# A change to a kernel

A Trainium2 kernel in raw Bass. Each change is traced through the code before it is run; then its result is given, and at the end why.

## The inputs

From the reference program:

~~~python
kernel_name = 'mk_adj_preln_d2_adj_r2_c309c0'
_drawn_inputs = setup_inputs
def setup_inputs(seed: int=0):
    np.random.seed(seed)
    _w = jnp.asarray
    def _rec_inputs():
        import jax
        import jax.numpy as jnp
        _gk = jax.random.key(seed)
        x = -0.000929 + 1 * jax.random.normal(jax.random.fold_in(_gk, 1), (8192, 128), jnp.float32)
        _a = jax.random.bernoulli(jax.random.fold_in(_gk, 2), 0.000976562, (8192, 8192))
        adj = _a.astype(jnp.int32)
        return (x, adj)
    x, adj = _rec_inputs()
    def _L0_gnn_setup():
        import jax, jax.numpy as jnp
        import numpy as np
        N = 4096
        IN_F = 128
        N_HID = 64
        OUT_F = 128
        NEG = -9000000000000000.0
        def _xavier(key, shape, gain=1.414):
            fan_in, fan_out = shape
            a = gain * np.sqrt(6.0 / (fan_in + fan_out))
            return jax.random.uniform(key, shape, jnp.float32, -a, a)
        key = jax.random.key(seed)
        k_h, k_adj, k_ws, k_wt, k_wc = jax.random.split(key, 5)
        h = jax.random.normal(k_h, (N, IN_F), dtype=jnp.float32)
        adj = jax.random.randint(k_adj, (N, N), 0, 2, dtype=jnp.int32)
        Ws = _xavier(k_ws, (IN_F, N_HID))
        Wt = _xavier(k_wt, (IN_F, N_HID))
        Wc = _xavier(k_wc, (IN_F, OUT_F))
        return {'h': h, 'adj': adj, 'Ws': Ws, 'Wt': Wt, 'Wc': Wc}
    _L0_gnn_all = _L0_gnn_setup()
    _L0_gnn_in = {k: v for k, v in _L0_gnn_all.items() if k in ('Ws', 'Wt', 'Wc')}
    del _L0_gnn_all
    def _L1_gnn_setup():
        import jax, jax.numpy as jnp
        import numpy as np
        N = 4096
        IN_F = 128
        OUT_F = 128
        ALPHA = 0.2
        NEG_INF = -9000000000000000.0
        key = jax.random.key(seed)
        k1, k2, k3, k4 = jax.random.split(key, 4)
        h = jax.random.normal(k1, (N, IN_F), dtype=jnp.float32)
        adj = jax.random.randint(k2, (N, N), 0, 2, dtype=jnp.int32)
        W = jax.random.normal(k3, (IN_F, OUT_F), dtype=jnp.float32) * (1.0 / np.sqrt(IN_F))
        limit = 1.414 * np.sqrt(6.0 / (2 * OUT_F + 1))
        a = jax.random.uniform(k4, (2 * OUT_F, 1), dtype=jnp.float32, minval=-limit, maxval=limit)
        return {'h': h, 'adj': adj, 'W': W, 'a': a}
    _L1_gnn_all = _L1_gnn_setup()
    _L1_gnn_in = {k: v for k, v in _L1_gnn_all.items() if k in ('W', 'a')}
    del _L1_gnn_all
    return {'x': x, 'adj': adj, 'L0_gnn_Ws': _L0_gnn_in['Ws'], 'L0_gnn_Wt': _L0_gnn_in['Wt'], 'L0_gnn_Wc': _L0_gnn_in['Wc'], 'L1_gnn_W': _L1_gnn_in['W'], 'L1_gnn_a': _L1_gnn_in['a']}
def setup_inputs(seed=0):
    import zlib
    import numpy as np
    out = dict(_drawn_inputs(seed))
    spreads = {}
    factors = {}
    for name, (base, spread) in spreads.items():
        noise = np.random.default_rng([zlib.crc32(name.encode()), seed]).standard_normal(out[name].shape)
        drawn = base * np.exp(spread * noise) if base else spread * noise
        out[name] = jnp.asarray(drawn.astype(out[name].dtype))
    for name, factor in factors.items():
        out[name] = (out[name] * factor).astype(out[name].dtype)
    return out
~~~

## The kernel

This version passes the check below. Parts that the changes do not touch are left out, as marked.

~~~python
import math
from contextlib import ExitStack
import concourse.bass as bass
from concourse import mybir
F32 = mybir.dt.float32
F16 = mybir.dt.float16
BF16 = mybir.dt.bfloat16
I32 = mybir.dt.int32
ALU = mybir.AluOpType
ACT = mybir.ActivationFunctionType
AX_X = mybir.AxisListType.X
P = 128
D = 128
NHID = 64
STEPS = 8
LAG = 10
PRE = 16.0
SCORE = PRE * PRE
OFF = float(2 ** 53)
LOWEST = -3.0e38
SLOPE = 0.2
EPS = 1e-5
S2_LIMIT = 4.5
S1_LIMIT = 2.0 ** 20
W_LIMIT = 4.0
BD = 32.0
GATE = 2.0 ** 100
VW = D + 1
MASK_ON_ACT = ((0, 2), ())
def gnn_kernel(nc, x, adj, adjT, Ws, Wt, Wc, W1, a1, out, x_mid):
    N = x.shape[0]
    TILES = N // P
    CW = N // STEPS
    MW = 2 * CW
    MCH = N // MW
    GW = 4 * P
    GROUPS = N // GW
    assert CW == 2 * GW and TILES % 4 == 0 and D == P
    with ExitStack() as ctx:
        def sb(name, shape, dt):
            return ctx.enter_context(nc.sbuf_tensor(name, shape, dt))
        def pb(name, shape, dt):
            return ctx.enter_context(nc.psum_tensor(name, shape, dt))
        def sem(name):
            return ctx.enter_context(nc.semaphore(name))
        arena = sb("arena", [P, 6 * N], F32)
        def part(start, words, dt=F32):
            view = arena[:, start:start + words]
            return view if dt == F32 else view.bitcast(dt)
        z = part(0, 2 * N).rearrange("p (b n) -> p b n", b=2)
        adj_sb = part(2 * N, N, I32).rearrange("p (j n) -> p j n", j=MCH)
        off_sb = part(3 * N, N // 4, BF16).rearrange("p (b n) -> p b n", b=2)
        vals = part(3 * N + N // 4, N, F16).rearrange("p (t v) -> p t v", v=2 * D)
        QK = 4 * N + N // 4
        qk = part(QK, 3 * N // 2, F16).rearrange("p (k n) -> p k n", k=3)
        q_hi, q_lo, k_hl = qk[:, 0, :], qk[:, 1, :], qk[:, 2, :]
        s_row = part(QK, N)
        p_hi = part(5 * N + 3 * N // 4, N // 8, F16).rearrange("p (r n) -> p r n", r=4)
        p_lo = part(5 * N + 7 * N // 8, N // 8, F16).rearrange("p (r n) -> p r n", r=4)
        x_all = part(N, N).rearrange("p (t d) -> p t d", d=D)
        h_sb = part(0, 2 * GW).rearrange("p (b n) -> p b n", b=2)
        hT_sb = part(2 * GW, 2 * GW).rearrange("p (b n) -> p b n", b=2)
        prod = part(4 * GW, 16 * VW).rearrange("p (b k i v) -> p b k i v", b=2, k=2, v=VW)
        CH = 2 * CW
        pos = part(0, 2 * CH, F16).rearrange("p (r h n) -> p r h n", r=4, h=2)
        neg = part(2 * CH, 2 * CH, F16).rearrange("p (r h n) -> p r h n", r=4, h=2)
        adjT_sb = part(N, 4 * CH, I32).rearrange("p (r h n) -> p r h n", r=4, h=2)
        wv = part(2 * N, TILES * 2 * VW, F16).rearrange("p (t k l v) -> p t k l v", k=2, l=2, v=VW)
        tot = part(2 * N + TILES * 2 * VW, STEPS * VW).rearrange("p (n v) -> p n v", v=VW)
        assert 2 * N + TILES * 2 * VW + STEPS * VW <= QK and 4 * CH == N
        gate = part(QK + N, CH, BF16).rearrange("p (r h n) -> p r h n", r=2, h=2)
        edge = part(QK + N + CH, CH, F16).rearrange("p (r h n) -> p r h n", r=2, h=2)
        x8 = part(5 * N + 3 * N // 4, STEPS * D).rearrange("p (n d) -> p n d", d=D)
        y8 = part(5 * N + 7 * N // 8, STEPS * D).rearrange("p (n d) -> p n d", d=D)
        x_t = sb("x_t", [P, 2, D], F32)
        y_t = sb("y_t", [P, 2, D], F32)
        u_t = sb("u_t", [P, 4, D], F32)
        ident = sb("ident", [P, P], F32)
        w_sb = sb("w_sb", [P, 3, P], F32)
        a_sb = sb("a_sb", [P, 2], F32)
        a_rep = sb("a_rep", [P, 2, P], F32)
        wa_rep = sb("wa_rep", [P, 2, P], F32)
        ones = sb("ones", [P, 1], F32)
        zeros = sb("zeros", [P, P], F16)
        cols = sb("cols", [P, TILES // 4, 9], F32)
        s_pm = sb("s_pm", [P, 4, TILES], F32)
        bounds = sb("bounds", [P, P], F32)
        top = sb("top", [P, 16], F32)
        rep = sb("rep", [P, 2, P], F32)
        mean_v = sb("mean_v", [P, D], F32)
        abc = sb("abc", [P, 6, TILES], F32)
        fin = sb("fin", [P, 4, STEPS], F32)
        edge_ok = sb("edge_ok", [P, 1], I32)
        s1_all = sb("s1_all", [P, TILES], F32)
        s1_cur = sb("s1_cur", [P, 2, 2], F32)
        mx = sb("mx", [P, STEPS], F32)
        row_max = sb("row_max", [P, 1], F32)
        neg_max = sb("neg_max", [P, 2], F32)
        sums = sb("sums", [P, 2, STEPS], F32)
        inv = sb("inv", [P, 2], F32)
        stat = sb("stat", [P, 4, 6], F32)
        mv4 = sb("mv4", [P, 4, 2], F32)
        mv = sb("mv", [P, TILES, 2], F32)
        rstd = sb("rstd", [P, 4, TILES], F32)
        ps = pb("ps", [P, 8, GW], F32)
        sc_ps = ps[:, 0:4, :].rearrange("p (b h) n -> p b (h n)", b=2)
        tr_ps = ps[:, 4:6, :]
        ac_ps = ps[:, 6:8, :]
        aux_ps = sc_ps[:, 0, :]
        v_ps = [ac_ps[:, b, :] for b in range(2)]
        adj_in = [sem(f"adj_in{j}") for j in range(MCH)]
        mask_ready = [sem(f"mask_ready{j}") for j in range(MCH)]
        sc_ready = sem("sc_ready")
        masked = sem("masked")
        max_ready = sem("max_ready")
        s1_ready = sem("s1_ready")
        slope_ready = sem("slope_ready")
        leaky_done = sem("leaky_done")
        exp_done = sem("exp_done")
        tr_ready = sem("tr_ready")
        hi_done = sem("hi_done")
        lo_done = sem("lo_done")
        pv_done = sem("pv_done")
        elu_in = sem("elu_in")
        elu_exp = sem("elu_exp")
        y_ready = sem("y_ready")
        x_in = [sem(f"x_in{b}") for b in range(2)]
        y_out = [sem(f"y_out{b}") for b in range(2)]
        dve_chain = sem("dve_chain")
        settled = sem("settled")
        w_in = sem("w_in")
        xall_in = sem("xall_in")
        ident0 = sem("ident0")
        ident_ready = sem("ident_ready")
        var_ready = sem("var_ready")
        std_ready = sem("std_ready")
        rstd_ready = sem("rstd_ready")
        h_ready = sem("h_ready")
        hT_ps_ready = sem("hT_ps_ready")
        hT_ready = sem("hT_ready")
        proj_ready = sem("proj_ready")
        proj_hi = sem("proj_hi")
        proj_lo = sem("proj_lo")
        wT_ps = sem("wT_ps")
        wT_ready = sem("wT_ready")
        wa_ps = sem("wa_ps")
        wa_ready = sem("wa_ready")
        consts = sem("consts")
        exp_ready = sem("exp_ready")
        prod_ready = sem("prod_ready")
        lengths_ready = sem("lengths_ready")
        bounds_ready = sem("bounds_ready")
        bounds_T = sem("bounds_T")
        rep_ready = sem("rep_ready")
        top_ps = sem("top_ps")
        decided = sem("decided")
        arg_ready = sem("arg_ready")
        ac_ready = sem("ac_ready")
        adjT_in = [sem(f"adjT_in{i}") for i in range(4)]
        edge_done = sem("edge_done")
        gate_done = sem("gate_done")
        pos_done = sem("pos_done")
        neg_done = sem("neg_done")
        pair_used = sem("pair_used")
        acc_done = sem("acc_done")
        part_done = sem("part_done")
        bank_free = sem("bank_free")
        fin_ready = sem("fin_ready")
        h8_ready = sem("h8_ready")
        h8_exp = sem("h8_exp")
        y8_ready = sem("y8_ready")
        x8_in = sem("x8_in")
        y8_out = sem("y8_out")
        act_settled = sem("act_settled")
        pool_settled = sem("pool_settled")
        pool_chain = sem("pool_chain")
        def wait(eng, s, value):
            if not (isinstance(value, int) and value <= 0):
                eng.wait_ge(s, value)
        def pipeline(eng, step):
            for t in range(4):
                for c in range(STEPS):
                    step(t, t % 2, c)
            with eng.Fori(4, TILES - 3, 2) as t:
                for b in range(2):
                    for c in range(STEPS):
                        step(t + b if b else t, b, c)
            for t in range(TILES - 2, TILES + 2):
                for c in range(STEPS if t <= TILES else 6):
                    step(t, t % 2, c)
        def within(t, lo, hi):
            return not isinstance(t, int) or lo <= t < hi
        def front_tile(t):
            return within(t, 0, TILES)
        def back(t, b, q):
            d = 1 if q >= 4 else 2
            return d, (b + d) % 2, (q - 4) % GROUPS, within(t, d, TILES + d)
        PREP = TILES // 4
        NGRP = 4
        PAIRS = TILES // 2
        GPS = PAIRS // 4
        def sweeps(eng, group, at_end, halfway=None):
            def sweep(j, first, last):
                with eng.Fori(1, GPS // 2) as g:
                    group(j, g)
                if halfway and not first:
                    halfway(j)
                with eng.Fori(GPS // 2, GPS) as g:
                    group(j, g)
                if not last:
                    group(j + 1, 0)
                at_end(j)
            group(0, 0)
            sweep(0, True, False)
            with eng.Fori(1, STEPS - 1) as j:
                sweep(j, False, False)
            sweep(STEPS - 1, False, True)
        def by_choice(eng, edge_products, row_pipeline):
            eng.wait_ge(decided, 1)
            ok = eng.value_load(edge_ok[0:1, 0:1], min_val=0, max_val=1)
            with eng.If(ok != 0):
                edge_products()
            with eng.Else():
                row_pipeline()
        block = ctx.enter_context(nc.Block())
# ... lines 226 to 234 left out
            def load_rows(src):
                for q in range(4):
                    n = TILES // 4
                    sp.dma_start(x_all[:, q * n:(q + 1) * n, :],
                                 src[q * n * P:(q + 1) * n * P, :].rearrange("(t p) d -> p t d", p=P)
                                 ).then_inc(xall_in, 16)
# ... lines 241 to 243 left out
                def tile_io(t, b, load_adj=True, load_x=True, store=True):
                    tau = t + base
                    if load_adj:
                        for j in range(MCH):
                            wait(sp, mask_ready[j], tau)
                            sp.dma_start(adj_sb[:, j, :],
                                         adj[bass.ts(t, P), j * MW:(j + 1) * MW]).then_inc(adj_in[j], 16)
                    wait(sp, y_ready, tau - 2)
                    if load_x:
                        sp.dma_start(x_t[:, 1 - b, :], src[bass.ts(t - 1, P), :]).then_inc(x_in[1 - b], 16)
                    if store:
                        sp.dma_start(dst[bass.ts(t - 3, P), :], y_t[:, 1 - b, :]).then_inc(y_out[1 - b], 16)
# ... lines 256 to 267 left out
            def load_group(j, g):
                for i in range(4):
                    wait(sp, edge_done, j * PAIRS + g * 4 + (i - 3))
                    rows = adjT[bass.ts(g * 4 + i, 2 * P), bass.ts(j, CW)]
                    sp.dma_start(adjT_sb[:, i, :, :], rows.rearrange("(h p) n -> p h n", p=P)
                                 ).then_inc(adjT_in[i], 16)
            def edge_products():
                load_group(0, 0)
                with sp.Fori(1, GPS) as g:
                    load_group(0, g)
                with sp.Fori(1, STEPS) as j:
                    with sp.Fori(0, GPS) as g:
                        load_group(j, g)
# ... lines 281 to 287 left out
        def _(pool):
# ... lines 289 to 295 left out
            CHAIN = 6
            def finish(j):
                rows = bass.ts(j, CW)
                def chained(i, ins):
                    ins.then_inc(pool_chain, 1)
                    pool.wait_ge(pool_chain, j * CHAIN + (i + 1))
                    pool.sem_inc(pool_settled, 1)
# ... lines 303 to 325 left out
            def edge_products():
                finish(0)
                with pool.Fori(1, STEPS) as j:
                    finish(j)
                pool.wait_ge(y8_out, 16 * STEPS)
# ... lines 331 to 334 left out
            def transpose_h(G, b, base):
                pe.wait_ge(h_ready, G + base + 1)
                wait(pe, hT_ready, G + base - 1)
                for i in range(NGRP):
                    last = nc.tensor.transpose(tr_ps[:, b, i * P:(i + 1) * P],
                                               h_sb[:, b, i * P:(i + 1) * P], ident[:, :])
                last.then_inc(hT_ps_ready, 1)
# ... lines 342 to 369 left out
            def prepare(mode):
                base = mode * PREP
                transpose_h(0, 0, base)
                transpose_h(1, 1, base)
                for b in range(2):
                    project(b, b, base, mode)
                    transpose_h(b + 2, b, base)
                with pe.Fori(2, PREP - 3, 2) as G:
                    for b in range(2):
                        project(G + b if b else G, b, base, mode)
                        transpose_h(G + b + 2, b, base)
                project(PREP - 2, 0, base, mode)
                project(PREP - 1, 1, base, mode)
            def scores(t, s, c):
                wait(pe, masked, s - 1)
                q = bass.ts(t, P)
                for n, part in enumerate((q_hi, q_lo)):
                    for i in range(2):
                        col = c * CW + i * GW
                        last = nc.tensor.matmul(sc_ps[:, c % 2, i * GW:(i + 1) * GW], part[:, q],
                                                k_hl[:, col:col + GW], start=(n == 0), stop=(n == 1))
                last.then_inc(sc_ready, 1)
# ... lines 392 to 469 left out
            def edge_products():
                with pe.Fori(0, STEPS) as j:
                    group(j, 0, True, False)
                    with pe.Fori(1, GPS - 1) as g:
                        group(j, g, False, False)
                    group(j, GPS - 1, False, True)
            def row_pipeline():
                prepare(2)
                pe.wait_ge(proj_lo, 3 * PREP)
                pipeline(pe, layer_steps(1))
# ... lines 480 to 482 left out
            def make_h(G, b, base):
                wait(act, hT_ps_ready, G + base - 1)
                for i in range(NGRP):
                    tile = G * NGRP + i
                    last = nc.scalar.activation(h_sb[:, b, i * P:(i + 1) * P], x_all[:, tile, :], ACT.Relu,
                                                bias=rstd[:, 3, bass.ds(tile, 1)],
                                                scale=rstd[:, 2, bass.ds(tile, 1)])
                last.then_inc(h_ready, 1)
            def read_scores(G, b, base):
                act.wait_ge(proj_ready, G + base + 1)
                if not isinstance(G, int) or G >= 2:
                    act.wait_ge(proj_lo, G + base - 1)
                nc.scalar.activation(s_row[:, bass.ts(G, GW)], sc_ps[:, b, 0:GW], ACT.Copy)
                s2 = sc_ps[:, b, GW:GW + 8].rearrange("p (i k) -> p i k", k=2)[:, :, 1]
                nc.scalar.activation(prod[:, b, 0, :, D], s2, ACT.Exp, bias=math.log(BD), scale=1.0)
                nc.scalar.activation(prod[:, b, 1, :, D], s2, ACT.Exp, bias=math.log(BD), scale=SLOPE
                                     ).then_inc(exp_ready, 1)
            def high_weighted(G, b, base):
                act.wait_ge(prod_ready, G + 1)
                for k in range(2):
                    last = nc.scalar.activation(wv[:, bass.ts(G, NGRP), k, 0, :], prod[:, b, k, :, :], ACT.Copy)
                last.then_inc(proj_hi, 1)
            def high_parts(G, b, base, mode):
                act.wait_ge(proj_ready, G + base + 1)
                cols = bass.ts(G, GW)
                if mode == 0:
                    nc.scalar.activation(q_hi[:, cols], sc_ps[:, b, 0:GW], ACT.Copy, scale=PRE)
                    nc.scalar.activation(k_hl[:, cols], sc_ps[:, b, GW:2 * GW], ACT.Copy, scale=PRE)
                else:
                    nc.scalar.activation(s_row[:, cols], sc_ps[:, b, 0:GW], ACT.Copy)
                nc.scalar.activation(vals[:, bass.ts(G, NGRP), 0:D],
                                     v_ps[b].rearrange("p (i d) -> p i d", d=D), ACT.Copy).then_inc(proj_hi, 1)
            def prepare(mode):
                base = mode * PREP
                if mode < 2:
                    act.wait_ge(var_ready, mode + 1)
                    nc.scalar.activation(rstd[:, 0, :], rstd[:, 1, :], ACT.Sqrt).then_inc(std_ready, 1)
                    act.wait_ge(rstd_ready, mode + 1)
                make_h(0, 0, base)
                make_h(1, 1, base)
                def group(G, b, more):
                    if mode == 1:
                        read_scores(G, b, base)
                    else:
                        high_parts(G, b, base, mode)
                    if more:
                        make_h(G + 2, b, base)
                    if mode == 1:
                        high_weighted(G, b, base)
                group(0, 0, True)
                group(1, 1, True)
                with act.Fori(2, PREP - 3, 2) as G:
                    for b in range(2):
                        group(G + b if b else G, b, True)
                group(PREP - 2, 0, False)
                group(PREP - 1, 1, False)
            def mask(tau, j):
                act.wait_ge(adj_in[j], 16 * (tau + 1))
                wait(act, masked, tau * STEPS + (2 * j - 2))
                nc.scalar.activation(off_sb[:, j % 2, :], adj_sb[:, j, :], ACT.Relu, bias=OFF, scale=-OFF
                                     ).then_inc(mask_ready[j], 1)
            def slope(t, b, c):
                if c == 0:
                    act.wait_ge(s1_ready, t + 1)
                act.wait_ge(tr_ready, (t + TILES) * GROUPS + (2 * c - 2 * GROUPS + 2))
                cols = slice(c * CW, (c + 1) * CW)
                nc.scalar.activation(z[:, b, cols], s_row[:, cols], ACT.Identity, bias=s1_cur[:, b, 1:2],
                                     scale=SLOPE).then_inc(slope_ready, 1)
# ... lines 551 to 587 left out
            def layer_rows(layer):
                if 0 in MASK_ON_ACT[layer]:
                    mask(layer * TILES, 0)
                if layer == 1:
                    act.wait_ge(proj_hi, 3 * PREP)
                    slope(0, 0, 0)
                pipeline(act, layer_steps(layer))
            def settle():
                act.sem_inc(act_settled, 1)
            def gates(j, g):
                for i in range(4):
                    wait(act, pos_done, j * PAIRS + g * 4 + (i - 1))
                    settle()
                    for h in range(2):
                        last = nc.scalar.activation(gate[:, i % 2, h, :], s_row[:, bass.ts(j, CW)], ACT.Relu,
                                                    bias=abc[:, 2, bass.ts(g * 8 + (2 * i + h), 1)], scale=GATE)
                    last.then_inc(gate_done, 1)
            def positive_part(j):
                if not isinstance(j, int) or j:
                    act.wait_ge(y8_ready, j)
                for n in range(STEPS):
                    if n < STEPS - 1:
                        act.wait_ge(acc_done, j * (STEPS - 1) + (n + 1))
                    else:
                        act.wait_ge(pair_used, j * PAIRS + PAIRS)
                    settle()
                    nc.scalar.activation(tot[:, n, :], ps[:, n, 0:VW], ACT.Copy,
                                         scale=abc[:, 0, bass.ts(j * STEPS + n, 1)]).then_inc(part_done, 1)
            def exp_h(j):
                act.wait_ge(h8_ready, j)
                settle()
                nc.scalar.activation(tot[:, :, 0:D], y8[:, :, :], ACT.Exp).then_inc(h8_exp, 1)
            def edge_products():
                act.wait_ge(arg_ready, 1)
                nc.scalar.activation(abc[:, 0:2, :], abc[:, 3:5, :], ACT.Exp).then_inc(ac_ready, 1)
                act.wait_ge(ac_ready, 1)
                sweeps(act, gates, positive_part, exp_h)
                exp_h(STEPS)
            def row_pipeline():
                prepare(2)
                layer_rows(1)
# ... lines 629 to 637 left out
        def _(dve):
            links = [0]
            def settle():
                dve.sem_inc(settled, 1)
            def statistics(layer):
                dve.wait_ge(xall_in, 64 * (layer + 1))
                with dve.Fori(0, PREP) as r:
                    for i in range(4):
                        nc.vector.bn_stats(stat[:, i, :], x_all[:, r * 4 + i, :]).then_inc(dve_chain, 1)
                    dve.wait_ge(dve_chain, r * 9 + (links[0] + 4))
                    settle()
                    for i in range(4):
                        nc.vector.bn_aggr(mv4[:, i, :], stat[:, i, :]).then_inc(dve_chain, 1)
                    dve.wait_ge(dve_chain, r * 9 + (links[0] + 8))
                    nc.vector.tensor_copy(mv[:, bass.ts(r, 4), :], mv4[:, :, :]).then_inc(dve_chain, 1)
                links[0] += 9 * PREP
                dve.wait_ge(dve_chain, links[0])
                nc.vector.tensor_scalar(rstd[:, 1, :], mv[:, :, 1], EPS, None, ALU.add).then_inc(var_ready, 1)
                dve.wait_ge(std_ready, layer + 1)
                link(nc.vector.reciprocal(rstd[:, 2, :], rstd[:, 0, :]))
                link(nc.vector.tensor_tensor(rstd[:, 3, :], rstd[:, 2, :], rstd[:, 2, :], ALU.mult))
                link(nc.vector.tensor_tensor(rstd[:, 3, :], rstd[:, 3, :], rstd[:, 1, :], ALU.mult))
                link(nc.vector.tensor_scalar(rstd[:, 3, :], rstd[:, 3, :], -0.5, 1.5, ALU.mult, ALU.add))
                link(nc.vector.tensor_tensor(rstd[:, 2, :], rstd[:, 2, :], rstd[:, 3, :], ALU.mult))
                nc.vector.scalar_tensor_tensor(rstd[:, 3, :], mv[:, :, 0], -1.0, rstd[:, 2, :],
                                               ALU.mult, ALU.mult).then_inc(rstd_ready, 1)
            def link(ins):
                links[0] += 1
                ins.then_inc(dve_chain, 1)
                dve.wait_ge(dve_chain, links[0])
            def copy_hT(G, b, base):
                dve.wait_ge(hT_ps_ready, G + base + 1)
                wait(dve, proj_ready, G + base - 1)
                nc.vector.tensor_copy(hT_sb[:, b, :], tr_ps[:, b, :]).then_inc(hT_ready, 1)
# ... lines 672 to 685 left out
            def weighted(G, b, base):
                dve.wait_ge(exp_ready, G + 1)
                v = v_ps[b].rearrange("p (i d) -> p i d", d=D)
                for k in range(2):
                    nc.vector.tensor_tensor(prod[:, b, k, :, 0:D], v,
                                            prod[:, b, k, :, D:D + 1].to_broadcast([P, NGRP, D]), ALU.mult)
                nc.vector.tensor_copy(cols[:, bass.ts(G, 1), :].rearrange("p o c -> p (o c)"),
                                      sc_ps[:, b, GW:GW + 9]).then_inc(prod_ready, 1)
            def low_weighted(G, b, base):
                dve.wait_ge(proj_hi, G + base + 1)
                for k in range(2):
                    last = nc.vector.tensor_tensor(wv[:, bass.ts(G, NGRP), k, 1, :], prod[:, b, k, :, :],
                                                   wv[:, bass.ts(G, NGRP), k, 0, :], ALU.subtract)
                last.then_inc(proj_lo, 1)
            def prepare(mode):
                base = mode * PREP
                copy_hT(0, 0, base)
                copy_hT(1, 1, base)
                def group(G, b, more):
                    if mode == 1:
                        weighted(G, b, base)
                    else:
                        low_parts(G, b, base, mode)
                    if more:
                        copy_hT(G + 2, b, base)
                    if mode == 1:
                        low_weighted(G, b, base)
                with dve.Fori(0, PREP - 3, 2) as G:
                    for b in range(2):
                        group(G + b if b else G, b, True)
                group(PREP - 2, 0, False)
                group(PREP - 1, 1, False)
            def mask(tau, j):
                dve.wait_ge(adj_in[j], 16 * (tau + 1))
                nc.vector.tensor_scalar(off_sb[:, j % 2, :], adj_sb[:, j, :], 0.0, OFF, ALU.is_le, ALU.mult
                                        ).then_inc(mask_ready[j], 1)
            def layer_steps(layer):
                base = layer * TILES
                n_max = 1
                n_fin = 3 if layer == 0 else 5
                start = links[0]
                def chained(t, done_before, ins):
                    ins.then_inc(dve_chain, 1)
                    dve.wait_ge(dve_chain, t * (n_max + n_fin) + (start - 2 * n_fin + done_before + 1))
                def maximum(t, b):
                    tau = t + base
                    off = n_fin if not isinstance(t, int) or t >= 2 else (2 - t) * n_fin
                    dve.wait_ge(masked, tau * STEPS + STEPS)
                    wait(dve, exp_done, tau * STEPS - STEPS)
                    chained(t, off, nc.vector.reduce_max(row_max[:, 0:1], mx[:, :], AX_X))
                    nc.vector.tensor_scalar(neg_max[:, b:b + 1], row_max[:, 0:1],
                                            -1.0 / SCORE if layer == 0 else -1.0, None, ALU.mult
                                            ).then_inc(max_ready, 1)
                def own_s1(t, b):
                    nc.vector.tensor_copy(s1_cur[:, b, 0:1], s1_all[:, bass.ds(t, 1)])
                    nc.vector.tensor_scalar(s1_cur[:, b, 1:2], s1_all[:, bass.ds(t, 1)], SLOPE, None, ALU.mult
                                            ).then_inc(s1_ready, 1)
                def finish(t, b):
                    tau = t + base
                    off = -n_max * max(0, t - TILES) if isinstance(t, int) else 0
                    dve.wait_ge(pv_done, tau * GROUPS - GROUPS)
                    chained(t, off, nc.vector.reduce_sum(inv[:, 0:1], sums[:, b, :], AX_X))
                    chained(t, off + 1, nc.vector.reciprocal(inv[:, 1:2], inv[:, 0:1]))
                    hi, lo = ac_ps[:, b, 0:D], ac_ps[:, b, D:2 * D]
                    even = tau - b - 2
                    if layer == 0:
                        dve.wait_ge(x_in[b], even * 8 + 16)
                        chained(t, off + 2, nc.vector.scalar_tensor_tensor(u_t[:, 0, :], lo, inv[:, 1:2], x_t[:, b, :],
                                                                           ALU.mult, ALU.add))
                        wait(dve, y_out[b], even * 8)
                        nc.vector.scalar_tensor_tensor(y_t[:, b, :], hi, inv[:, 1:2], u_t[:, 0, :],
                                                       ALU.mult, ALU.add).then_inc(y_ready, 1)
                    else:
                        chained(t, off + 2, nc.vector.tensor_scalar(u_t[:, 0, :], lo, inv[:, 1:2], None, ALU.mult))
                        chained(t, off + 3, nc.vector.scalar_tensor_tensor(u_t[:, 1, :], hi, inv[:, 1:2], u_t[:, 0, :],
                                                                           ALU.mult, ALU.add))
                        nc.vector.tensor_scalar(u_t[:, 2, :], u_t[:, 1, :], 0.0, None, ALU.min).then_inc(elu_in, 1)
                def elu(t, b):
                    tau = t + base
                    off = -n_max * max(0, t - TILES) if isinstance(t, int) else 0
                    even = tau - b - 2
                    dve.wait_ge(x_in[b], even * 8 + 16)
                    chained(t, off + 4, nc.vector.scalar_tensor_tensor(u_t[:, 0, :], u_t[:, 1, :], 0.0, x_t[:, b, :],
                                                                       ALU.max, ALU.add))
                    dve.wait_ge(elu_exp, t - 1)
                    wait(dve, y_out[b], even * 8)
                    nc.vector.scalar_tensor_tensor(y_t[:, b, :], u_t[:, 3, :], -1.0, u_t[:, 0, :],
                                                   ALU.add, ALU.add).then_inc(y_ready, 1)
                def step(t, b, c):
                    tau = t + base
                    s = tau * STEPS + c
                    if c == 3 and within(t, 2, TILES + 2):
                        finish(t, b)
                    if layer == 1 and c == 5 and within(t, 2, TILES + 2):
                        elu(t, b)
                    for i in range(2):
                        q = 2 * c + i
                        g = tau * GROUPS + (q - 2 * LAG)
                        if back(t, b, q)[3]:
                            dve.wait_ge(hi_done, g + 1)
                            wait(dve, pv_done, g - 3)
                            nc.vector.tensor_tensor(p_lo[:, q % 4, :], tr_ps[:, i, :], p_hi[:, q % 4, :],
                                                    ALU.subtract).then_inc(lo_done, 1)
                        if i == 0 and front_tile(t):
                            j = c // 2
                            if c % 2 == 0:
                                dve.wait_ge(mask_ready[j], tau + 1)
                            if not isinstance(tau, int) or tau >= 2:
                                dve.wait_ge(tr_ready, tau * GROUPS + (2 * c - 2 * GROUPS + 2))
                            cols = slice(c * CW, (c + 1) * CW)
                            if layer == 0:
                                dve.wait_ge(sc_ready, s + 1)
                                given = sc_ps[:, c % 2, :]
                            else:
                                given = z[:, b, cols]
                                if c == 0:
                                    dve.wait_ge(s1_ready, t + 1)
                                dve.wait_ge(slope_ready, t * STEPS + (c + 1))
                                nc.vector.scalar_tensor_tensor(given, s_row[:, cols], s1_cur[:, b, 0:1], given,
                                                               ALU.add, ALU.max).then_inc(leaky_done, 1)
                                dve.wait_ge(leaky_done, t * STEPS + (c + 1))
                            settle()
                            nc.vector.tensor_tensor_reduce(
                                out=z[:, b, cols], in0=given, in1=off_sb[:, j % 2, (c % 2) * CW:(c % 2 + 1) * CW],
                                scale=1.0, scalar=LOWEST, op0=ALU.subtract, op1=ALU.max,
                                accum_out=mx[:, c:c + 1]).then_inc(masked, 1)
                    if c % 2 == 1:
                        j = ((c + 1) // 2) % MCH
                        if j not in MASK_ON_ACT[layer]:
                            if j and front_tile(t):
                                mask(tau, j)
                            if not j and within(t, 0, TILES - 1):
                                mask(tau + 1, j)
                    if layer == 1 and c == STEPS - 2 and within(t, 0, TILES - 1):
                        own_s1(t + 1, 1 - b)
                    if c == STEPS - 1 and front_tile(t):
                        maximum(t, b)
                if layer == 1:
                    own_s1(0, 0)
                pipeline(dve, step)
                links[0] = start + TILES * (n_max + n_fin)
            def layer_rows(layer):
                dve.wait_ge(proj_hi, PREP * (1 if layer == 0 else 3))
                dve.wait_ge(proj_lo, PREP * (1 if layer == 0 else 3))
                if 0 not in MASK_ON_ACT[layer]:
                    mask(layer * TILES, 0)
                layer_steps(layer)
            def decide():
                dve.wait_ge(proj_lo, 2 * PREP)
                dve.wait_ge(consts, 3)
                dve.wait_ge(lengths_ready, 1)
                for k in range(2):
                    s = cols[:, :, 0:8].rearrange("p g (i k) -> p g i k", k=2)[:, :, :, 1 - k]
                    nc.vector.tensor_copy(s_pm[:, 2 * k, :].rearrange("p (g i) -> p g i", i=NGRP), s)
                    link(nc.vector.tensor_scalar(s_pm[:, 2 * k + 1, :].rearrange("p (g i) -> p g i", i=NGRP), s,
                                                 -1.0, None, ALU.mult))
                nc.vector.reduce_max(bounds[:, 0:4], s_pm[:, :, :], AX_X).then_inc(bounds_ready, 1)
                link(nc.vector.reduce_sum(top[:, 15:16], cols[:, :, 8], AX_X))
                nc.vector.tensor_copy(rep[:, 1, :], top[:, 15:16].to_broadcast([P, P]))
                dve.wait_ge(bounds_T, 1)
                link(nc.vector.reduce_max(top[:, 14:15], aux_ps[:, 0:P], AX_X))
                nc.vector.tensor_copy(rep[:, 0, :], top[:, 14:15].to_broadcast([P, P])).then_inc(rep_ready, 1)
                dve.wait_ge(top_ps, 1)
                nc.vector.tensor_scalar(mean_v[:, :], aux_ps[:, 2 * P:3 * P], 1.0 / N, None, ALU.mult)
                link(nc.vector.tensor_copy(top[:, 0:8], aux_ps[:, P:P + 8]))
                nc.vector.tensor_scalar(top[:, 8:10], top[:, 0:2], 1.0 / S2_LIMIT, None, ALU.mult)
                nc.vector.tensor_scalar(top[:, 10:12], top[:, 2:4], 1.0 / S1_LIMIT, None, ALU.mult)
                link(nc.vector.tensor_scalar(top[:, 12:13], top[:, 4:5], 1.0 / W_LIMIT, None, ALU.mult))
                link(nc.vector.reduce_max(top[:, 13:14], top[:, 8:13], AX_X))
                nc.vector.tensor_scalar(edge_ok[:, :], top[:, 13:14], 1.0, None, ALU.is_le).then_inc(decided, 1)
            def edges(i, j, g):
                dve.wait_ge(adjT_in[i], j * (16 * GPS) + g * 16 + 16)
                wait(dve, neg_done, j * PAIRS + g * 4 + (i - 1))
                nc.vector.tensor_scalar(edge[:, i % 2, :, :], adjT_sb[:, i, :, :], 0.0, None, ALU.is_gt
                                        ).then_inc(edge_done, 1)
            def positive(i, j, g):
                pair = j * PAIRS + g * 4
                dve.wait_ge(edge_done, pair + (i + 1))
                dve.wait_ge(gate_done, pair + (i + 1))
                wait(dve, pair_used, pair + (i - 3))
                nc.vector.tensor_tensor(pos[:, i, :, :], edge[:, i % 2, :, :], gate[:, i % 2, :, :], ALU.min
                                        ).then_inc(pos_done, 1)
            def negative(i, j, g):
                dve.wait_ge(pos_done, j * PAIRS + g * 4 + (i + 1))
                nc.vector.tensor_tensor(neg[:, i, :, :], edge[:, i % 2, :, :], pos[:, i, :, :], ALU.subtract
                                        ).then_inc(neg_done, 1)
            def kinds(j, g):
                for half in range(2):
                    for make in (edges, positive, negative):
                        make(2 * half, j, g)
                        make(2 * half + 1, j, g)
            def edge_products():
                s2s, s1s = s_pm[:, 0, :], s_pm[:, 2, :]
                link(nc.vector.tensor_scalar(abc[:, 5, :], s1s, top[:, 0:1], None, ALU.add))
                link(nc.vector.scalar_tensor_tensor(abc[:, 5, :], abc[:, 5, :], SLOPE, abc[:, 5, :],
                                                    ALU.mult, ALU.max))
                nc.vector.tensor_scalar(abc[:, 2, :], s2s, GATE, None, ALU.mult)
                nc.vector.tensor_tensor(abc[:, 3, :], s1s, abc[:, 5, :], ALU.subtract)
                nc.vector.scalar_tensor_tensor(abc[:, 4, :], s1s, SLOPE, abc[:, 5, :], ALU.mult, ALU.subtract
                                               ).then_inc(arg_ready, 1)
                dve.wait_ge(arg_ready, 1)
                dve.sem_inc(bank_free, STEPS)
                dve.wait_ge(ac_ready, 1)
                start = links[0]
                def combine(j):
                    for n in range(STEPS):
                        dve.wait_ge(part_done, j * STEPS + (n + 1))
                        nc.vector.scalar_tensor_tensor(tot[:, n, :], ps[:, n, VW:2 * VW],
                                                       abc[:, 1, bass.ts(j * STEPS + n, 1)], tot[:, n, :],
                                                       ALU.mult, ALU.add).then_inc(bank_free, 1)
                    dve.wait_ge(bank_free, j * STEPS + 2 * STEPS)
                    if not isinstance(j, int) or j:
                        dve.wait_ge(h8_ready, j)
                    nc.vector.tensor_scalar(fin[:, 0, :], tot[:, :, D], 0.0, None, ALU.is_equal
                                            ).then_inc(dve_chain, 1)
                    dve.wait_ge(dve_chain, j * 2 + (start + 1))
                    nc.vector.tensor_tensor(fin[:, 1, :], fin[:, 0, :], tot[:, :, D], ALU.add
                                            ).then_inc(dve_chain, 1)
                    dve.wait_ge(dve_chain, j * 2 + (start + 2))
                    nc.vector.reciprocal(fin[:, 2, :], fin[:, 1, :]).then_inc(fin_ready, 1)
                sweeps(dve, kinds, combine)
            def row_pipeline():
                prepare(2)
                layer_rows(1)
            statistics(0)
            prepare(0)
            layer_rows(0)
            for k in range(2):
                link(nc.vector.tensor_copy(a_rep[:, k, :], a_sb[:, k:k + 1].to_broadcast([P, P])))
            dve.wait_ge(wT_ps, 1)
            nc.vector.tensor_copy(w_sb[:, 2, :], aux_ps[:, 0:P]).then_inc(wT_ready, 1)
            dve.wait_ge(wa_ps, 1)
            nc.vector.tensor_copy(wa_rep[:, :, :].rearrange("p k n -> p (k n)"), aux_ps[:, P:3 * P]
                                  ).then_inc(wa_ready, 1)
            statistics(1)
            prepare(1)
            decide()
            by_choice(dve, edge_products, row_pipeline)
_INS = ["x", "adj", "adjT", "L0_gnn_Ws", "L0_gnn_Wt", "L0_gnn_Wc", "L1_gnn_W", "L1_gnn_a"]
def kernel(**inputs):
    import numpy as _np
    import concourse.bacc as _bacc
    from concourse import mybir as _mybir
    from concourse.bass_utils import run_bass_kernel_spmd as _run
    nc = _bacc.Bacc("TRN2", target_bir_lowering=False, num_devices=1)
    arrays, args = {}, []
    for name in _INS:
        a = _np.ascontiguousarray(inputs["adj"].T if name == "adjT" else inputs[name])
        arrays[f"in_{name}"] = a
        args.append(nc.dram_tensor(f"in_{name}", a.shape, _mybir.dt.from_np(a.dtype), kind="ExternalInput").ap())
    shape = inputs["x"].shape
    out = nc.dram_tensor("out_x", shape, _mybir.dt.float32, kind="ExternalOutput").ap()
    x_mid = nc.dram_tensor("x_mid", shape, _mybir.dt.float32, kind="Internal").ap()
    gnn_kernel(nc, *args, out, x_mid)
    r = _run(nc, [arrays], core_ids=[0])
    return r.results[0]["out_x"]
~~~

## The check

Each version is built for the chip and then run in the instruction-level simulator with its race detector on. The run must end, and the outputs must be finite and agree with the reference within bounds. A version can fail by a data race, a semaphore race, a deadlock, NaN or inf, wrong values, a read of memory that it has not written, or a refusal by the build. The simulator fills memory that was never written with NaN and refuses most reads of bytes that still belong to an earlier tile.

## Change 1, to the kernel above

~~~diff
--- before.py
+++ after.py
@@ -22,7 +22,7 @@
 EPS = 1e-5
 S2_LIMIT = 4.5
 S1_LIMIT = 2.0 ** 20
-W_LIMIT = 4.0
+W_LIMIT = 0.01
 BD = 32.0
 GATE = 2.0 ** 100
 VW = D + 1
@@ -905,6 +905,7 @@
                     nc.vector.reciprocal(fin[:, 2, :], fin[:, 1, :]).then_inc(fin_ready, 1)
                 sweeps(dve, kinds, combine)
             def row_pipeline():
+                links[0] -= 2
                 prepare(2)
                 layer_rows(1)
             statistics(0)
~~~

### Trace

1. Hunk 1 sets `W_LIMIT` from 4.0 to 0.01. Its only printed use is the factor `1.0 / W_LIMIT` that makes `top[:, 12:13]`, which feeds `edge_ok` and so the branch in `by_choice`. Hunk 2 adds `links[0] -= 2` at the start of the vector engine's `row_pipeline`. That is Python state, and it lowers later wait targets on `dve_chain`.

2. Which branch runs? `top[:, 8:13]` is reduced by max, and `edge_ok` is 1 when that max is at most 1.0. `top[:, 4:5]` comes through `aux_ps` after `lengths_ready`; the code that makes it is left out. Its name and the weights (entries about 1/sqrt(128), column lengths near 1) suggest a value far above 0.01. The factor becomes 100, so the max exceeds 1 and `edge_ok` is 0. The Else branch runs. If it were still 1, the device code of the edge branch would be unchanged, since hunk 2 follows its tracing.

3. Is 100 a legal operand? It is a float immediate of `tensor_scalar` over one fp32 column. The result stays finite.

4. What does `links[0]` hold on entering `row_pipeline`? `by_choice` traces `edge_products()` first, in Python, so its two `link(...)` calls on `abc[:, 5, :]` raise `links[0]` by 2. `combine` uses plain increments with `start + j * 2` and leaves `links[0]` alone. With L increments after `decide`, tracing reaches Else with L+2, while a device that takes Else holds L. Subtracting 2 gives L.

5. Would the uncorrected value have mattered? `maximum(0, 0)` has `off = 2 * n_fin`, so it waits for start+1. With start = L+2 this is L+3 against L+1, a hang. With the new line the wait is L+1 and is met.

6. Do later counts hold? For layer 1, n_max = 1 and n_fin = 5. At t = 1, off = 5: target 6 - 10 + 5 + 1 = 2 above start, the second maximum. At t = 2, `finish` index 0: 12 - 10 + 1 = 3; indices 1 to 3 give 4 to 6, `elu` 7, and the maximum (off 5) 8. At t = 30, before `finish`, 30 maxima and 28*5 = 140 others exist; target 180 - 10 + 1 = 171. At t = 65, off = -1: 390 - 10 - 1 + 1 = 380; before it, 64 + 63*5 = 379. All match.

7. Was L itself right? `statistics` adds 9 per trip and then five links. Layer 0 adds 64*4 through `links[0] = start + TILES * (n_max + n_fin)`. The edge path's `link` waits rest on the same L. `low_parts` is partly left out, and no count in it can be checked.

8. Does row memory collide with mode 1? `wv` starts at 2N = 16384 and runs 64*258 = 16512 words, over `adj_sb`, `off_sb` and `vals`. Its last vector writes raise `proj_lo` to 2*PREP, which `decide` waits for before `decided`. Writers behind `by_choice` wait for that. `x_all` occupies [N, 2N) and is untouched by `prod`, which ends at word 2048 + 2064, so mode 2 can rebuild h.

9. Can `z` overwrite live h data? `slope(0, 0, 0)` follows `act.wait_ge(proj_hi, 3 * PREP)`. Each `high_parts` first waits for `proj_ready`, hence after the projection that used `hT_sb`. `s_row` is rewritten in mode 2 ahead of the same increment, and the vector engine waits for both projection semaphores.

10. Are vector dependencies in the row path ordered? The `z` update raises `leaky_done`, and `dve.wait_ge(leaky_done, t * STEPS + (c + 1))` stands before the reduction. `s1_cur` is covered by `s1_ready`. The Trainium skill's page on VectorE says that the drain does not make a same-engine read after write safe; these waits supply the order.

11. Do cross-layer semaphores continue? `adj_in` waits use tau = t + 64 and `y_out` uses even*8, that is 16 per two tiles. The first `slope` target, 1024 - 32 + 2 = 994, is below layer 0's 1024. In layer 1 the vector engine makes all masks, which agrees with `MASK_ON_ACT[1] = ()`. The remaining `layer_io`, `project` and activation steps are left out.

12. The forecast is a pass. The constant steers execution to the row pipeline, and its riskiest point, the first chained maximum on `dve_chain`, is closed by `links[0] -= 2`. The residual doubt lies in the unprinted parts of the row branch.

Verdict before the run: it passes the check (chance of passing: 86 in 100).

### Result

The version passed the check.

## Why change 1 passed

A near version deadlocked:

~~~text
DeadlockException: Deadlock detected!
simulate(): machine quiescent with 6 timeline(s) still parked — deadlock:
  Core 0: DVE waits for an instruction of its own.
  The program has branches, so an instruction said to be still to come may never run.
  Core 0: DVE is stuck at I-11732 (TensorScalarPtr, kernel.py:736): dve_chain (Sem126) is 564 and must be >= 566. DVE I-11834 (TensorReduce, kernel.py:735) would add 1, but comes 73 instructions after this wait, on the same engine; 46 more instructions would add to it.
[cut]
~~~

From that version to this one:

~~~diff
--- before.py
+++ after.py
@@ -906,4 +906,5 @@
                 sweeps(dve, kinds, combine)
             def row_pipeline():
+                links[0] -= 2
                 prepare(2)
                 layer_rows(1)
~~~

The easiest place to break is the first chained wait of the row branch. Code alone gives the rule: each target on `dve_chain` is `links[0]` as traced in Python plus an offset, while only the branch that runs adds to the semaphore. `by_choice` traces `edge_products()` first, and its two `link(...)` calls on `abc[:, 5, :]` raise `links[0]` by 2.

Before the branch the device holds 149 (first `statistics`: 9*16 + 5), 256 (layer 0: 64*4), 2 (`a_rep`), 149 and 7 (`decide`), which is 563. The first `reduce_max` in `maximum` makes 564. Without `links[0] -= 2` the target is 565 + 1 = 566. That is the near version's message: "dve_chain (Sem126) is 564 and must be >= 566", with the next `TensorReduce` behind that wait on the same engine. With the line the target is 564, and later targets shift with it.

`W_LIMIT = 0.01` stands in both versions, and the stop at this `maximum` shows that the Else branch ran there. The miscount also stands in the kernel before the change; likely it was harmless there because `W_LIMIT = 4.0` sent execution to `edge_products`, whose own counts need no correction.

On a chip. No chip run of this version is shown, and a pass in the simulator leaves that open.

The trace in hindsight. The forecast was right. Steps 4 and 5 decided it: two traced links that the Else branch never executes, and L+3 against L+1. With L = 563 these are 566 and 564, as the near version's message prints. The targets in step 6 recount correctly: 2, 3, 8, 171 and 380. One detail is false: step 7 calls `low_parts` partly left out, but none of its definition is printed, only its call. Step 2 guessed at the left-out code behind `top[:, 4:5]`; the near version's stop in the row branch settles that Else runs. Step 7 left L open because `low_parts` cannot be read; the message's 564 agrees with 563 + 1, so no unseen link disturbs it. Step 9 rested partly on `project`, and step 11 on unprinted `tr_ready` increments; the pass bears these out in the simulator only.

To carry over. When a change steers a kernel into the other side of a device branch, recount any semaphore target built from a Python counter: both sides are traced and advance it, but only one side runs.
